# A change to a kernel

A Trainium2 kernel in raw Bass. Each change is traced through the code before it is run; then its result is given, and at the end why.

## The inputs

The reference program's inputs, by name, type and shape:

~~~text
x: float32 [100000, 32]
src: int32 [25000]
dst: int32 [25000]
edge_attr_16: float32 [25000, 16]
edge_weight: float32 [25000]
L0_gnn_kernel: float32 [16, 1024]
L0_gnn_bias: float32 [1024]
L1_gnn_W1: float32 [64, 32]
L1_gnn_b1: float32 [32]
L1_gnn_gamma1: float32 [32]
L1_gnn_beta1: float32 [32]
L1_gnn_W2: float32 [32, 32]
L1_gnn_b2: float32 [32]
L1_gnn_gamma2: float32 [32]
L1_gnn_beta2: float32 [32]
L3_gnn_beta: float32 [1]
L3_gnn_W1: float32 [32, 64]
L3_gnn_b1: float32 [64]
L3_gnn_W2: float32 [64, 32]
L3_gnn_b2: float32 [32]
~~~

## The kernel

This version passes the check below. Parts that the changes do not touch are left out, as marked.

~~~python
import concourse.bass as bass
from concourse import mybir
from contextlib import ExitStack
# ... lines 4 to 9 stand in the diff
P = 128
D = 32
BOND = 16
# ... lines 13 to 18 left out
def gnn(nc, x, src, dst, attr, weight, bond_k, bond_b, w1a, b1a, g1a, be1a, w1b, b1b, g1b, be1b,
        beta3, w3a, b3a, w3b, b3b, out):
    NODES = x.shape[0]
    EDGES = src.shape[0]
    TILES = -(-EDGES // (P * 4)) * 4
    SLOTS = P * TILES
    QUADS = TILES // 4
    FULL_P = EDGES // TILES
    REST = EDGES - FULL_P * TILES
    assert FULL_P == P - 1 and 0 < REST < TILES
    SORT_C = 256
# ... lines 30 to 34 left out
    W_AT, DST_AT, X_AT = BOND, BOND + 1, BOND + 2
    ROW = X_AT + D
    XROW = D + 1
    LOS = -(-NODES // P)
    LO_H = LOS // 2
    LAST_N = LOS * P
    XROWS = 71
    XCH = (NODES // P) // XROWS
    assert XCH * XROWS == NODES // P
    XLEFT = NODES - P * XCH * XROWS
# ... lines 45 to 51 stand in the diff
    ctx = ExitStack()
    with ctx:
        def sb(name, shape, dt=FP32):
            return ctx.enter_context(nc.sbuf_tensor(name, shape, dt))
        def pb(name, shape, dt=FP32):
            return ctx.enter_context(nc.psum_tensor(name, shape, dt))
        def sem(name):
            return ctx.enter_context(nc.semaphore(name))
        def dram(name, shape, dt=FP32):
            return nc.dram_tensor(name, shape, dt, kind="Internal").ap()
# ... lines 62 to 64 left out
        nodes_x = dram("nodes_x", (NODES, XROW))
        x1_table, x2_table, y1_table = (dram(n, (SLOTS, D)) for n in ("x1_table", "x2_table", "y1_table"))
        y2_table, y3_table = (dram(n, (SLOTS, D)) for n in ("y2_table", "y3_table"))
        h_table = dram("h_table", (SLOTS, D))
        rows = sb("rows", [P, TILES, ROW])
        x_src = rows[:, :, X_AT:ROW]
        x_dst_rows = sb("x_dst_rows", [P, TILES, XROW])
        x_dst = x_dst_rows[:, :, 0:D]
        buf_ab = sb("buf_ab", [P, 2, TILES + 2, D])
        wide_a, wide_b, wide_c = buf_ab[:, 0], buf_ab[:, 1], sb("wide_c", [P, TILES + 2, D])
        buf_a, buf_b, buf_c = (w[:, 0:TILES, :] for w in (wide_a, wide_b, wide_c))
        x_state = rows[:, :, :].rearrange("p t r -> p (t r)")[:, 0:TILES * D].rearrange("p (t d) -> p t d", d=D)
        spare = x_dst_rows[:, :, :].rearrange("p t k -> p (t k)")
# ... lines 78 to 84 left out
        early2 = x_dst_rows[:, :, :].rearrange("p t k -> p (t k)")
        cnt, tot, run, turned_last = (early2[:, n * 896:n * 896 + w] for n, w in
                                      enumerate((LOS, LOS, LOS, 7 * P)))
        ones_wide = early2[:, 4 * 896:4 * 896 + LOS]
        attr_in = rows[:, :, :].rearrange("p t r -> p (t r)")[:, 0:TILES * BOND].rearrange(
            "p (t k) -> p t k", k=BOND)
# ... lines 91 to 109 left out
        dst_index = sb("dst_index", [P, TILES], I32)
# ... lines 111 to 147 left out
        mean = sb("mean", [P, TILES])
        var = sb("var", [P, TILES])
        eps_c = sb("eps_c", [P, 1])
# ... lines 151 to 158 stand in the diff
        b1_row = sb("b1_row", [1, P])
        b2_row = sb("b2_row", [1, P])
        bn_par = sb("bn_par", [P, 4, D])
        beta_c = sb("beta_c", [P, 1])
        w3a_bd = sb("w3a_bd", [P, P])
        w3b_bd = sb("w3b_bd", [P, H2])
# ... lines 165 to 168 left out
        idle_row = sb("idle_row", [P, D])
        sums = sb("sums", [P, 2, D])
        bn_mean = sb("bn_mean", [P, D])
# ... lines 172 to 183 stand in the diff
        moves, key_turned = 0, []
        for level in range(1, ID_BITS + 1):
# ... lines 186 to 188 left out
                key_turned += [key_pair[moves % 2], key_pair[(moves + 1 + crossing) % 2]]
                moves += 2
# ... lines 191 to 201 stand in the diff
        for t in range(2):
            r = slice(H2 * t, H2 * t + H2)
            weight_loads += [(w3b_bd[r, D * t:D * t + D], w3b), (b3a_c[r, :], b3a.unsqueeze(1))]
        iotas = sem("iotas")
        ident_made = sem("ident_made")
# ... lines 207 to 210 left out
        packed_done = sem("packed_done")
        rows_stored = sem("rows_stored")
# ... lines 213 to 219 stand in the diff
        sorted_stored = sem("sorted_stored")
        keys_back = sem("keys_back")
# ... lines 222 to 232 left out
        last_known = sem("last_known")
        got_dst = [sem(f"got_dst{c}") for c in range(NC)]
# ... lines 235 to 240 stand in the diff
        h_stored = sem("h_stored")
        count_known = sem("count_known")
# ... lines 243 to 254 left out
        root_ready = sem("root_ready")
        rooted = sem("rooted")
# ... lines 257 to 263 stand in the diff
        hid_done = sem("hid_done")
        exp_ready = sem("exp_ready")
        exp_done = sem("exp_done")
        x_loaded = [sem(f"x_loaded{n}") for n in range(2)]
        x_added = sem("x_added")
        x_stored = [sem(f"x_stored{n}") for n in range(2)]
# ... lines 270 to 277 stand in the diff
                    if q < QUADS:
                        first(q, q % 2)
                    if q:
                        second(q - 1, (q - 1) % 2)
                return
            with eng.Fori(0, LOOPS) as i:
                for j in range(LOOP + 1):
                    if j < LOOP:
                        first(i * LOOP + j, j % 2)
                    if j:
                        second(i * LOOP + j - 1, (j - 1) % 2)
            first(QUADS - 1, (QUADS - 1) % 2)
            second(QUADS - 1, (QUADS - 1) % 2)
# ... lines 291 to 296 left out
        def quad(buf, q):
            return buf[:, bass.ds(q * 4, 4), :].rearrange("p t d -> p (t d)")
        def slots_norm(of, to, sq):
            return [(of[:, a:b], to[:, a:b], sq[:, a:b], mean[:, a:b], var[:, a:b]) for a, b in CHUNKS]
# ... lines 301 to 307 stand in the diff
        def _(sp):
            def by_edge(to, of):
                full = FULL_P * TILES
                yield sp.dma_start(to[0:FULL_P, 0:TILES], of[0:full].rearrange("(p t) k -> p t k", t=TILES))
                yield sp.dma_start(to[FULL_P:P, 0:REST], of[full:EDGES].unsqueeze(0))
            sp.wait_ge(keys_blank, 1)
            for to in (src_raw, key_i):
                for load in by_edge(to[:, :].unsqueeze(2), src.unsqueeze(1)):
                    load.then_inc(src_in, 16)
            sp.wait_ge(edges_blank, 1)
            for to, of in ((attr_in, attr), (key_prev[:, :].unsqueeze(2), weight.unsqueeze(1)),
                           (dst_index[:, :].unsqueeze(2), dst.unsqueeze(1))):
# ... lines 320 to 322 left out
            sp.dma_start(sorted_keys[0:1].unsqueeze(0), zero1[:, :]).then_inc(sorted_stored, 16)
# ... lines 324 to 340 left out
            sp.dma_start(last_left[:, :], node_last[full:NODES].unsqueeze(1)).then_inc(last_back, 16)
# ... lines 342 to 344 left out
            def by_slot(table):
                return table.rearrange("(p t) d -> p t d", p=P)
            sp.wait_ge(zeros_made, 1)
            for table in (y2_table, y3_table):
                for n in range(4):
                    sp.dma_start(table.rearrange("(p t) d -> p (t d)", p=P)[:, n * ZEROS:(n + 1) * ZEROS],
                                 x_ring[0][:, 0:ZEROS]).then_inc(zeros_stored, 16)
# ... lines 352 to 358 stand in the diff
                sp.dma_start(buf_b, by_slot(h_table)).then_inc(h_back, 16)
                sp.wait_ge(state_made, 2)
                sp.dma_start(by_slot(x2_table), x_state).then_inc(state_stored, 16)
                sp.wait_ge(h_put, 16 * vw * 2)
                sp.dma_start(buf_a, by_slot(h_table)).then_inc(h_back, 16)
                sp.wait_ge(state_made, 3)
                sp.dma_start(by_slot(y1_table), buf_c).then_inc(state_stored, 16)
                sp.wait_ge(y_put, 16 * (vw + 2) * 2)
                sp.wait_ge(h_put, 16 * vw * 3)
                sp.dma_start(buf_a, by_slot(h_table)).then_inc(h_back, 16)
                sp.dma_start(buf_c, by_slot(y3_table)).then_inc(y3_back, 16)
                sp.wait_ge(y3_back, 16)
                sp.wait_ge(state_stored, 16 * 3)
            narrow_or_wide(sp, layers)
        @block.scalar
        def _(act):
            act.wait_ge(blocks_blank, 1)
            for to, of in weight_loads:
# ... lines 377 to 379 left out
            def load(c):
                if c >= 2:
                    act.wait_ge(x_stored[c % 2], 16 * (c // 2))
                act.dma_start(x_ring[c % 2][:, :], x_rows(x, c)).then_inc(x_loaded[c % 2], 16)
            def pad(c, ring, tail, padded, to):
# ... lines 385 to 387 left out
                act.activation(padded[:, :, D], tail, ACT.Copy).then_inc(x_padded, 1)
                act.activation(padded[:, :, 0:D], ring, ACT.Copy).then_inc(x_padded, 1)
# ... lines 390 to 392 left out
            padded_rows = nodes_x[0:full].rearrange("(p c r) k -> c p r k", c=XCH, r=XROWS)
            left = x_ring[XCH % 2][0:XLEFT, 0:D]
            load(0)
            act.wait_ge(last_back, 32)
            for c in range(XCH):
                if c + 1 < XCH:
                    load(c + 1)
                pad(c, x_ring[c % 2][:, :].rearrange("p (r d) -> p r d", d=D),
                    last_sb[:, c * XROWS:(c + 1) * XROWS], x_pad[c % 2], padded_rows[c])
                act.wait_ge(x_added, c + 1)
                act.dma_start(x_rows(out, c), x_ring[c % 2][:, :]).then_inc(x_stored[c % 2], 16)
            act.wait_ge(x_stored[XCH % 2], 16 * (XCH // 2))
            act.dma_start(left, x[full:NODES, :]).then_inc(x_loaded[XCH % 2], 16)
            pad(XCH, left.unsqueeze(1), last_left[:, :], x_pad[XCH % 2][0:XLEFT, 0:1],
                nodes_x[full:NODES].unsqueeze(1))
# ... lines 408 to 410 left out
            def square(part):
                act.wait_ge(centred, normed[0] + part + 1)
                of = act_parts[part]
                act.activation(of[2], of[1], ACT.Square).then_inc(squared, 1)
            def root(part):
                act.wait_ge(root_ready, normed[0] + part + 1)
                v = act_parts[part][4]
                act.activation(v, v, ACT.Sqrt, bias=eps_c[:, :], scale=1.0 / D).then_inc(rooted, 1)
            def norm(parts):
                act_parts[:] = parts
                for n in range(len(parts) + 1):
                    if n < len(parts):
                        square(n)
                    if n:
                        root(n - 1)
                normed[0] += len(parts)
            act_parts = []
            def edge_norm():
                for n, (a, b) in enumerate(CHUNKS):
                    act.wait_ge(centred, normed[0] + n + 1)
                    act.activation(buf_b[:, a:b], buf_c[:, a:b], ACT.Square).then_inc(squared, 1)
                act.wait_ge(root_ready, normed[0] + NC)
                act.activation(bn_scale[:, :], bn_scale[:, :], ACT.Sqrt, bias=eps_c[:, :], scale=1.0 / EDGES)\
                    .then_inc(rooted, NC)
                normed[0] += NC
            def copy_turned(stage, blocks):
                def copy(q, s):
                    act.wait_ge(turned, stage * QUADS + q + 1)
                    act.wait_ge(lin_mm, stage * QUADS + q + 1)
                    act.activation(w_t[s][:, 0:blocks, :], ps_t[s][:, 0:blocks, :], ACT.Copy)\
                        .then_inc(copied, 1)
                return copy
            def take(stage):
                def move(q, s):
                    act.wait_ge(lin_mm, stage * QUADS + q + 3)
                    act.activation(quad(buf_c, q), ps_o[s][:, 0, :], ACT.Copy).then_inc(lin_used, 1)
                return move
            def hidden(q, s):
                act.wait_ge(hid_mm, q + 1)
                act.wait_ge(lin_mm, 3 * QUADS + q + 1)
                act.activation(r_t[s][:, :, :], ps_u[s][:, :, 0:P], ACT.Relu, bias=b3a_c[:, :])\
                    .then_inc(hid_done, 1)
            for n in range(2):
                act.wait_ge(x_stored[n], 16 * ((XCH + 2 - n) // 2))
# ... lines 455 to 472 stand in the diff
                norm(live_norm(vw))
                first_then_second(act, copy_turned(1, 2), take(1))
                edge_norm()
                first_then_second(act, copy_turned(2, 1), take(2))
# ... lines 477 to 480 left out
                act.activation(buf_b, buf_b, ACT.Exp).then_inc(exp_done, 1)
                first_then_second(act, copy_turned(3, 1), hidden)
                normed[0] = NC
            narrow_or_wide(act, layers)
        @block.gpsimd
        def _(gp):
            gp.iota(edge_id[:, 0:TILES], pattern=[[1, TILES]], base=0, channel_multiplier=TILES)\
                .then_inc(iotas, 1)
            gp.iota(edge_id[:, TILES:SORT_C], pattern=[[1, SORT_C - TILES]], base=SLOTS,
                    channel_multiplier=SORT_C - TILES).then_inc(iotas, 1)
            gp.iota(slot_id[:, :], pattern=[[1, TILES]], base=0, channel_multiplier=TILES).then_inc(iotas, 1)
            gp.iota(lo_iota[:, :], pattern=[[1, LOS]], base=0, channel_multiplier=0,
                    allow_small_or_imprecise_dtypes=True).then_inc(iotas, 1)
            gp.iota(col_i[:, :], pattern=[[1, SORT_C]], base=0, channel_multiplier=0).then_inc(iotas, 1)
            gp.iota(part_i[:, :], pattern=[[1, 1]], base=0, channel_multiplier=1).then_inc(iotas, 1)
# ... lines 496 to 502 stand in the diff
                             pattern=[[-1, P]], channel_multiplier=1).then_inc(ident_made, 1)
            gp.affine_select(out=ones_full[:, :], in_=ones_full[:, :], compare_op=ALU.is_gt, fill=0.0,
                             base=FULL_P, pattern=[[0, P]], channel_multiplier=-1).then_inc(ident_made, 1)
            def gather(to, table, index, t, signal):
                gp.indirect_dma_start(out=to, out_offset=None, in_=table,
                                      in_offset=bass.IndirectOffsetOnAxis(ap=index[:, t:t + 1], axis=0),
                                      bounds_check=table.shape[0] - 1,
                                      oob_is_err=False).then_inc(signal, 16)
            def scatter(table, index, of, t, signal):
                gp.indirect_dma_start(out=table, in_=of, in_offset=None,
                                      out_offset=bass.IndirectOffsetOnAxis(ap=index[:, t:t + 1], axis=0),
                                      bounds_check=table.shape[0] - 1, oob_is_err=False).then_inc(signal, 16)
            gp.wait_ge(edges_blank, 1)
            gp.wait_ge(src_in, 16 * 4)
            for t in range(TILES):
                gather(packed[:, t, X_AT:ROW], x, src_raw, t, got_xs)
            gp.wait_ge(rows_stored, 16)
            gp.wait_ge(src_known, 1)
            for t in range(TILES):
                gather(rows[:, t, :], edge_rows, row_index, t, got_rows)
            gp.wait_ge(dst_known, 1)
# ... lines 524 to 530 stand in the diff
            gp.wait_ge(count_known, 1)
            def layers(vw):
                gathers, puts_h, puts_y = [0], [0], [0]
                def at_live(buf, table):
                    for j in range(1, 1 + vw):
                        gather(buf[:, j, :], table, live_last, j, got_live)
                def put_h():
                    puts_h[0] += 1
                    gp.wait_ge(h_made, puts_h[0])
                    for j in range(1, 1 + vw):
                        scatter(h_table, live_slot, wide_b[:, j, :], j, h_put)
                    gp.wait_ge(h_put, 16 * vw * puts_h[0])
                def put_y(table):
                    puts_y[0] += 1
                    gp.wait_ge(y_made, puts_y[0])
                    for j in range(vw + 2):
                        scatter(table, live_y, wide_b[:, j, :], j, y_put)
                    gp.wait_ge(y_put, 16 * (vw + 2) * puts_y[0])
                gp.wait_ge(last_listed, 1)
                at_live(x_live, x1_table)
                gp.wait_ge(slot_listed, 1)
                put_h()
                gp.wait_ge(state_stored, 16 * 2)
                at_live(x_live, x2_table)
                put_h()
                gp.wait_ge(state_stored, 16 * 3)
                at_live(wide_b, y1_table)
                gp.wait_ge(y_listed, 1)
                put_y(y2_table)
                at_live(wide_b, y2_table)
                put_y(y3_table)
                at_live(wide_b, y3_table)
                put_h()
                for n in range(2):
                    gp.wait_ge(x_stored[n], 16 * ((XCH + 2 - n) // 2))
                for t in range(TILES):
                    if t % 4 == 0:
                        gp.wait_ge(lin_used, 3 * QUADS + t // 4 + 3)
                    scatter(out, tail_index, x_state[:, t, :], t, out_rows)
                gp.wait_ge(out_rows, 16 * TILES)
            narrow_or_wide(gp, layers)
        @block.vector
        def _(v):
            steps = [0]
            def step(ins):
                steps[0] += 1
                ins.then_inc(dve_step, 1)
            def settle():
                v.wait_ge(dve_step, steps[0])
            def link(ins):
                step(ins)
                settle()
            small = [0]
            def pe_does():
                small[0] += 1
                v.sem_inc(to_pe, 1)
                v.wait_ge(from_pe, small[0])
            def over_t(a, n):
                return a.unsqueeze(1).to_broadcast([P, n, D])
            step(v.memset(key_i[:, :], NODES))
            step(v.memset(src_raw[:, :], NODES))
            settle()
            v.sem_inc(keys_blank, 1)
            step(v.memset(attr_in, 0.0))
            step(v.memset(key_prev[:, :], 0.0))
            step(v.memset(dst_index[:, :], 0))
            step(v.memset(packed, 0.0))
            settle()
            v.sem_inc(edges_blank, 1)
            step(v.memset(zero1[:, :], 0.0))
# ... lines 601 to 611 stand in the diff
            link(v.tensor_copy(key_a[:, :], key_i[:, :]))
            step(v.tensor_scalar(key_b[:, :], key_a[:, :], -1.0, float(HALF - 1), ALU.mult, ALU.add))
            step(v.tensor_scalar(key_t[:, :], key_a[:, :], float(HALF), None, ALU.is_lt))
# ... lines 615 to 617 left out
            settle()
# ... lines 619 to 634 left out
            step(v.tensor_copy(packed[:, :, 0:BOND], attr_in))
            step(v.tensor_copy(packed[:, :, W_AT], key_prev[:, :]))
            step(v.tensor_copy(packed[:, :, DST_AT], dst_index[:, :]))
            settle()
            v.sem_inc(packed_done, 1)
# ... lines 640 to 673 left out
            v.sem_inc(sorted_done, 1)
# ... lines 675 to 691 left out
            v.sem_inc(src_known, 1)
# ... lines 693 to 741 left out
            v.sem_inc(last_made, 1)
            v.wait_ge(weights_in, 16 * len(weight_loads))
# ... lines 744 to 747 left out
            for c in range(XCH):
# ... lines 749 to 751 left out
                v.sem_inc(x_added, 1)
# ... lines 753 to 755 left out
            v.sem_inc(x_added, 1)
# ... lines 757 to 759 left out
            v.sem_inc(zeros_made, 1)
# ... lines 761 to 764 left out
            v.sem_inc(dst_known, 1)
            normed = [0]
            def centre(parts, n):
                of, to, _, m, _ = parts[n]
                link(v.tensor_reduce(out=m, in_=of, op=ALU.add, axis=AX.X))
                link(v.tensor_scalar(m, m, 1.0 / D, None, ALU.mult))
                link(v.tensor_tensor(to, of, bcast(m, D), ALU.subtract))
                v.sem_inc(centred, 1)
            def spread(parts, n):
                v.wait_ge(squared, normed[0] + n + 1)
                link(v.tensor_reduce(out=parts[n][4], in_=parts[n][2], op=ALU.add, axis=AX.X))
                v.sem_inc(root_ready, 1)
            def scale(parts, n):
                _, to, _, _, var_n = parts[n]
                v.wait_ge(rooted, normed[0] + n + 1)
                link(v.reciprocal(var_n, var_n))
                link(v.scalar_tensor_tensor(to, to, 0.0, bcast(var_n, D), ALU.max, ALU.mult))
# ... lines 782 to 796 left out
            def batch_norm(n, to):
                over_edges(buf_c)
                link(v.tensor_scalar(bn_mean[:, :], ps_small[:, 0:D], 1.0 / EDGES, None, ALU.mult))
                for a, b in CHUNKS:
                    link(v.tensor_tensor(buf_c[:, a:b], buf_c[:, a:b], over_t(bn_mean[:, :], b - a), ALU.subtract))
                    v.sem_inc(centred, 1)
                v.wait_ge(squared, normed[0] + NC)
                over_edges(buf_b)
                link(v.tensor_copy(bn_scale[:, :], ps_small[:, 0:D]))
                v.sem_inc(root_ready, NC)
                v.wait_ge(rooted, normed[0] + NC)
                normed[0] += NC
                link(v.reciprocal(bn_scale[:, :], bn_scale[:, :]))
                link(v.tensor_tensor(bn_scale[:, :], bn_scale[:, :], bn_par[:, 2 * n, :], ALU.mult))
                link(v.tensor_tensor(buf_c, buf_c, over_t(bn_scale[:, :], TILES), ALU.mult))
                link(v.tensor_tensor(buf_c, buf_c, over_t(bn_par[:, 2 * n + 1, :], TILES), ALU.add))
                link(v.tensor_scalar(to, buf_c, 0.0, None, ALU.max))
            def group_prefix(buf, largest=False, live_sums=False):
# ... lines 815 to 825 left out
                settle()
# ... lines 827 to 834 left out
                settle()
# ... lines 836 to 842 left out
            def tails_back(to, of):
                link(v.tensor_tensor(to[:, :, :], of[:, :, :], bcast(is_tail[:, :], D), ALU.mult))
                for d in range(D):
                    step(v.tensor_tensor_scan(to[:, ::-1, d], not_tail[:, ::-1], to[:, ::-1, d], 0.0,
                                              op0=ALU.mult, op1=ALU.add))
                settle()
                carry_back()
                for d in range(D):
# ... lines 851 to 888 stand in the diff
            settle()
            link(v.tensor_tensor(live[:, :], live[:, :], var[:, :], ALU.mult))
            link(v.tensor_reduce(out=mean[:, 0:1], in_=live[:, :], op=ALU.add, axis=AX.X))
            link(v.tensor_copy(wide[:, :], mean[:, 0:1].to_broadcast([P, D])))
# ... lines 893 to 902 stand in the diff
                link(v.tensor_tensor(work, payload, live[:, :], ALU.mult))
                link(v.scalar_tensor_tensor(work, var[:, :], float(1 << bits), work, ALU.mult, ALU.add))
# ... lines 905 to 911 left out
            def list_live(vw):
                entries = slice(1, 1 + vw)
# ... lines 914 to 917 left out
                settle()
# ... lines 919 to 922 left out
                settle()
                link(v.scalar_tensor_tensor(live_last[:, entries], live_empty[:, entries], float(NOWHERE), part,
                                            ALU.mult, ALU.add))
                v.sem_inc(last_listed, 1)
# ... lines 927 to 931 left out
                v.sem_inc(slot_listed, 1)
# ... lines 933 to 947 left out
                link(v.tensor_copy(wide[:, :], own_tail[:, 0:1].to_broadcast([P, D])))
# ... lines 949 to 953 left out
                link(v.tensor_tensor(live_ids[:, entries], part, live_empty[:, entries], ALU.subtract))
# ... lines 955 to 973 left out
                v.sem_inc(y_listed, 1)
# ... lines 975 to 977 left out
            def layers(vw):
# ... lines 979 to 985 left out
                v.wait_ge(h_stored, 16)
                v.wait_ge(state_kept, 1)
                v.wait_ge(state_stored, 16)
# ... lines 989 to 991 left out
                v.sem_inc(h_made, 1)
                v.wait_ge(h_back, 16)
                v.sem_inc(input_ready, 1)
                v.wait_ge(lin_used, 2 * QUADS + 2)
                batch_norm(0, buf_a)
                v.sem_inc(input_ready, 1)
                v.wait_ge(lin_used, 3 * QUADS + 2)
# ... lines 999 to 1001 left out
                v.sem_inc(state_made, 1)
                live_arrived()
                layer_norm(live_norm(vw))
                v.sem_inc(h_made, 1)
# ... lines 1006 to 1008 left out
                v.sem_inc(state_made, 1)
                for turn in range(2):
# ... lines 1011 to 1017 left out
                    v.sem_inc(y_made, 1)
                live_arrived()
                link(v.tensor_tensor(x_live[:, entries], x_live[:, entries], wide_b[:, entries], ALU.add))
                v.wait_ge(state_stored, 16 * 3)
                layer_norm(live_norm(vw))
                v.sem_inc(h_made, 1)
# ... lines 1024 to 1029 left out
                group_prefix(buf_c, largest=True)
                tails_back(buf_d, buf_c)
                link(v.tensor_tensor(buf_b, buf_b, buf_d, ALU.subtract))
                v.sem_inc(exp_ready, 1)
                v.wait_ge(exp_done, 1)
                link(v.tensor_tensor(buf_a, buf_a, buf_b, ALU.mult))
                group_prefix(buf_a)
                group_prefix(buf_b)
                link(v.tensor_scalar(buf_b, buf_b, 1e-30, None, ALU.max))
                link(v.reciprocal(buf_b, buf_b))
                link(v.tensor_tensor(buf_a, buf_a, buf_b, ALU.mult))
                v.sem_inc(input_ready, 1)
                def add_quad(q, s):
                    v.wait_ge(lin_mm, 3 * QUADS + q + 3)
                    v.tensor_tensor(quad(x_state, q), quad(x_state, q), ps_o[s][:, 0, :], ALU.add)\
                        .then_inc(lin_used, 1)
                first_then_second(v, add_quad, lambda q, s: None)
                v.wait_ge(lin_used, 4 * QUADS + 2)
# ... lines 1048 to 1050 left out
        @block.tensor
        def _(pe):
# ... lines 1053 to 1056 left out
            def turn_keys(keys):
                asked()
                pe.transpose(ps_t[0][:, 0, :], keys[:, 0:P], ident[:, :])
                pe.transpose(ps_t[0][:, 1, :], keys[:, P:2 * P], ident[:, :]).then_inc(from_pe, 1)
            def turn_wide(a):
                asked()
                pe.transpose(ps_small[0:D, :], a, ident[:, :]).then_inc(from_pe, 1)
            def turn_back(a):
                asked()
                pe.transpose(ps_small[:, 0:D], a, ident[0:D, 0:D]).then_inc(from_pe, 1)
            def group_carry(buf, last=TILES - 1):
                turn_wide(buf[:, last, :])
# ... lines 1069 to 1077 left out
            def turn(stage, *bufs):
                def one(q, s):
                    pe.wait_ge(copied, stage * QUADS + q + 1)
                    for n, buf in enumerate(bufs):
                        last = pe.transpose(ps_t[s][:, n, :], quad(buf, q), ident[:, :])
                    last.then_inc(turned, 1)
# ... lines 1084 to 1102 stand in the diff
                pe.matmul(ps_o[s][:, 0, :], w_t[s][:, 0, :], w1s_bd[:, :], start=False, stop=False)
                pe.matmul(ps_o[s][:, 0, :], w_t[s][:, 1, :], w1d_bd[:, :], start=False, stop=True)\
                    .then_inc(lin_mm, 1)
            def second_products(q, s):
                ready(2, q)
                pe.matmul(ps_o[s][:, 0, :], ones[0:1, :], b2_row[:, :], start=True, stop=False)
                pe.matmul(ps_o[s][:, 0, :], w_t[s][:, 0, :], w2_bd[:, :], start=False, stop=True)\
                    .then_inc(lin_mm, 1)
            def mlp_products(q, s):
                ready(3, q)
                pe.wait_ge(hid_done, q + 1)
                for u in range(2):
                    r = slice(64 * u, 64 * u + 64)
                    last = pe.matmul(ps_u[s][:, u, 0:P], w3a_bd[r, :], w_t[s][r, 0, :], start=True, stop=True)
                last.then_inc(hid_mm, 1)
                pe.wait_ge(hid_done, q + 3)
                pe.matmul(ps_o[s][:, 0, :], ones[0:1, :], b3b_row[:, :], start=True, stop=False)
                for u in range(2):
                    last = pe.matmul(ps_o[s][:, 0, H2 * u:H2 * u + H2], r_t[s][:, u, :], w3b_bd[:, :],
                                     start=False, stop=u == 1)
# ... lines 1123 to 1129 stand in the diff
            turn_wide(wide[:, :])
            def count(t, s, start=False, stop=False):
                pe.wait_ge(hot_made, 2 * t + 2)
                for h in range(2):
                    last = pe.matmul(ps_o[h][:, :, :].rearrange("p a b -> p (a b)")[:, 0:LO_H], hot_hi[s][:, :],
                                     hot_lo[s][:, h * LO_H:(h + 1) * LO_H], start=start, stop=stop)
                last.then_inc(hot_used, 1)
# ... lines 1137 to 1144 left out
            pe.sem_inc(counted, 1)
            asked()
            for h in range(2):
                part = cnt[:, h * LO_H:(h + 1) * LO_H]
                pe.matmul(ps_u[0][:, h, 0:LO_H], upper[:, :], part, start=True, stop=True)
                last = pe.matmul(ps_u[1][:, h, 0:LO_H], ones[:, :], part, start=True, stop=True)
            last.then_inc(from_pe, 1)
            asked()
            for b in range(-(-LOS // P)):
                w = min(P, LOS - b * P)
                last = pe.transpose(ps_t[b // 4][0:w, b % 4, :], run[:, b * P:b * P + w], ident[:, :])
            last.then_inc(from_pe, 1)
            pe.wait_ge(weights_in, 16 * len(weight_loads))
# ... lines 1158 to 1168 stand in the diff
            pe.wait_ge(count_known, 1)
            def layers(vw):
                turn_wide(wide[:, :])
                turn_back(carry_t[:, 1:P + 1])
                turn_wide(wide[:, :])
                pe.wait_ge(input_ready, NC + 1)
                first_then_second(None, turn(1, buf_a, buf_b), pair_products)
                over_edges()
                over_edges()
                pe.wait_ge(input_ready, NC + 2)
                first_then_second(None, turn(2, buf_a), second_products)
                over_edges()
                over_edges()
                group_carry(buf_c)
                group_carry(buf_c)
                for _ in range(2):
                    group_carry(wide_b, vw + 1)
                group_carry(buf_c)
                tail_carry(buf_d)
                group_carry(buf_a)
                group_carry(buf_b)
                pe.wait_ge(input_ready, NC + 3)
                first_then_second(None, turn(3, buf_a), mlp_products)
# ... lines 1192 to 1194 left out
def kernel(**inputs):
    import numpy as np
    import concourse.bacc as bacc
# ... lines 1198 to 1205 stand in the diff
             "L1_gnn_gamma2", "L1_gnn_beta2", "L3_gnn_beta", "L3_gnn_W1", "L3_gnn_b1", "L3_gnn_W2", "L3_gnn_b2"]
    nc = bacc.Bacc("TRN2", target_bir_lowering=False, num_devices=1)
    arrays, args = {}, []
    for name in names:
        arrays[f"in_{name}"] = a[name]
        args.append(nc.dram_tensor(f"in_{name}", a[name].shape, mb.dt.from_np(a[name].dtype),
                                   kind="ExternalInput").ap())
    args.append(nc.dram_tensor("out_x", a["x"].shape, mb.dt.float32, kind="ExternalOutput").ap())
    gnn(nc, *args)
    return run(nc, [arrays], core_ids=[0]).results[0]["out_x"]
~~~

## The check

Each version is built for the chip and then run in the instruction-level simulator with its race detector on. The run must end, and the outputs must be finite and agree with the reference within bounds. A version can fail by a data race, a semaphore race, a deadlock, NaN or inf, wrong values, a read of memory that it has not written, or a refusal by the build. The simulator fills memory that was never written with NaN and refuses most reads of bytes that still belong to an earlier tile.

## Change 1, to the kernel above

~~~diff
--- before.py
+++ after.py
@@ -4,6 +4,7 @@
 FP32 = mybir.dt.float32
 I32 = mybir.dt.int32
 F16 = mybir.dt.float16
+BF16 = mybir.dt.bfloat16
 ALU = mybir.AluOpType
 ACT = mybir.ActivationFunctionType
 AX = mybir.AxisListType
@@ -45,7 +46,11 @@
     HOT = 4
     HOT_LOOP = 28
     LOOP = 8
-    NC = -(-TILES // 32)
+    CHUNK = 28
+    NC = -(-TILES // CHUNK)
+    PARTS = 3
+    BLOCKS = BOND * D // P
+    PER_BLOCK = BOND // BLOCKS
     LOOPS = QUADS // LOOP
     ZEROS = TILES * D // 4
     assert LOOPS * LOOP == QUADS - 1
@@ -151,8 +156,10 @@
         ident = sb("ident", [P, P])
         ones = sb("ones", [P, P])
         ones_full = sb("ones_full", [P, P])
-        bond_w = sb("bond_w", [P, BOND * D])
-        bond_bd = sb("bond_bd", [P, P])
+        ident_half = sb("ident_half", [P, P], BF16)
+        spread_k = sb("spread_k", [PARTS * BOND, BLOCKS * P], BF16)
+        bond_w = sb("bond_w", [P, BLOCKS, D])
+        bond_bias = sb("bond_bias", [D, D])
         w1s_bd = sb("w1s_bd", [P, P])
         w1d_bd = sb("w1d_bd", [P, P])
         w2_bd = sb("w2_bd", [P, P])
@@ -172,12 +179,22 @@
         bn_scale = sb("bn_scale", [P, D])
         w_t = [sb(f"w_t{n}", [P, 2, P]) for n in range(2)]
         r_t = [sb(f"r_t{n}", [P, 2, P]) for n in range(2)]
-        prod = sb("prod", [P, 2, BOND * D])
+        norm_t = [sb(f"norm_t{n}", [P, 4 * P]) for n in range(2)]
         x_ring = [sb("x_ring0", [P, XROWS * D]),
                   buf_ab[:, :, :, :].rearrange("p a t d -> p (a t d)")[:, TILES * ROW:TILES * ROW + XROWS * D]]
         ps_t = [pb(f"ps_t{n}", [P, 4, P]) for n in range(2)]
         ps_u = [pb(f"ps_u{n}", [P, 2, BOND * D]) for n in range(2)]
         ps_o = [pb(f"ps_o{n}", [P, 4, P]) for n in range(2)]
+        bond_t = [w_t[n][:, :, :].rearrange("p a b -> p (a b)").bitcast(BF16)[0:PARTS * BOND, :]
+                  for n in range(2)]
+        ps_bond = [ps_o[n][:, 2:4, :].rearrange("p a b -> p (a b)").bitcast(BF16)[0:PARTS * BOND, :]
+                   for n in range(2)]
+        pairs = x_ring[0][:, 0:4 * 4 * P].rearrange("p (h b s) -> p h b s", h=2, b=2)
+        REPEATED = TILES * PARTS * BOND // 2
+        norm_again = [wide_b.rearrange("p t d -> p (t d)")[:, REPEATED + n * 4 * P:REPEATED + (n + 1) * 4 * P]
+                      for n in range(2)]
+        bond_parts = wide_b.rearrange("p t d -> p (t d)").bitcast(BF16)[:, 0:TILES * PARTS * BOND]\
+            .rearrange("p (t n k) -> p t n k", n=PARTS, k=BOND)
         ps_key = ps_t[0][:, 0:2, :].rearrange("p a b -> p (a b)")
         ps_small = ps_t[1][:, 0, :]
         key_pair = (key_a, key_b)
@@ -191,11 +208,12 @@
             moves += level + (level < ID_BITS)
         key_sorted = key_pair[moves % 2]
         weight_loads = [(bn_par[:, n, :], p.partition_broadcast(P)) for n, p in enumerate((g1a, be1a, g1b, be1b))]
-        weight_loads.append((beta_c[:, :], beta3.partition_broadcast(P)))
+        weight_loads += [(beta_c[:, :], beta3.partition_broadcast(P)),
+                         (bond_w[:, :, :], bond_k.rearrange("p (b i) -> p b i", i=D)), (bond_bias[:, :], bond_b)]
         for t in range(4):
             r = slice(32 * t, 32 * t + 32)
             weight_loads += [
-                (bond_w[r, :], bond_k), (bond_bd[r, r], bond_b), (w1s_bd[r, r], w1a[0:D, :]),
+                (w1s_bd[r, r], w1a[0:D, :]),
                 (w1d_bd[r, r], w1a[D:2 * D, :]), (w2_bd[r, r], w1b), (b1_row[0:1, r], b1a.unsqueeze(0)),
                 (b2_row[0:1, r], b1b.unsqueeze(0)), (b3b_row[0:1, r], b3b.unsqueeze(0)),
                 (w3a_bd[r, H2 * (t % 2):H2 * (t % 2) + H2], w3a)]
@@ -213,7 +231,6 @@
         weights_in = sem("weights_in")
         blocks_blank = sem("blocks_blank")
         dve_step = sem("dve_step")
-        bond_step = sem("bond_step")
         to_pe = sem("to_pe")
         from_pe = sem("from_pe")
         sorted_done = sem("sorted_done")
@@ -235,6 +252,7 @@
         got_xs = sem("got_xs")
         state_made = sem("state_made")
         state_stored = sem("state_stored")
+        state_spread = sem("state_spread")
         state_kept = sem("state_kept")
         zeros_made = sem("zeros_made")
         zeros_stored = sem("zeros_stored")
@@ -257,7 +275,12 @@
         input_ready = sem("input_ready")
         turned = sem("turned")
         copied = sem("copied")
-        bond_mm = sem("bond_mm")
+        repeated = sem("repeated")
+        parts_made = sem("parts_made")
+        bond_copied = sem("bond_copied")
+        bond_spread = sem("bond_spread")
+        pairs_made = sem("pairs_made")
+        pairs_used = sem("pairs_used")
         lin_mm = sem("lin_mm")
         lin_used = sem("lin_used")
         hid_mm = sem("hid_mm")
@@ -270,8 +293,7 @@
         out_rows = sem("out_rows")
         final_made = sem("final_made")
         block = ctx.enter_context(nc.Block())
-        CHUNKS = [(t, min(t + 32, TILES)) for t in range(0, TILES, 32)]
-        STEPS = 5
+        CHUNKS = [(t, min(t + CHUNK, TILES)) for t in range(0, TILES, CHUNK)]
         def first_then_second(eng, first, second):
             if eng is None:
                 for q in range(QUADS + 1):
@@ -301,7 +323,7 @@
         def live_norm(vw):
             cols = slice(1, 1 + vw)
             return [(x_live[:, cols], wide_b[:, cols], wide_c[:, cols], live_t[:, cols], live_empty[:, cols])]
-        NORM0 = slots_norm(x_dst, buf_a, buf_b)
+        NORM0 = slots_norm(x_dst, buf_a, buf_c)
         def bcast(a, n):
             return a.unsqueeze(len(a.shape)).to_broadcast(list(a.shape) + [n])
         @block.sync
@@ -352,7 +374,7 @@
             sp.wait_ge(input_ready, NC)
             sp.dma_start(by_slot(h_table), buf_a).then_inc(h_stored, 16)
             sp.wait_ge(state_made, 1)
-            sp.dma_start(by_slot(x1_table), buf_c).then_inc(state_stored, 16)
+            sp.dma_start(by_slot(x1_table), buf_a).then_inc(state_stored, 16)
             sp.wait_ge(count_known, 1)
             def layers(vw):
                 sp.wait_ge(h_put, 16 * vw)
@@ -455,18 +477,32 @@
             act.sem_inc(copied, 2)
             act.sem_inc(hid_done, 2)
             act_parts[:] = NORM0
-            copy = copy_turned(0, 1)
-            for n in range(NC + 3):
-                if n < NC:
-                    square(n)
-                if 1 <= n <= NC:
-                    root(n - 1)
-                if n >= 3:
-                    for q in range(CHUNKS[n - 3][0] // 4, CHUNKS[n - 3][1] // 4):
-                        copy(q, q % 2)
+            def copy_bond_and_norm(q, s):
+                act.wait_ge(turned, q + 1)
+                act.wait_ge(lin_mm, q + 1)
+                act.activation(bond_t[s], ps_bond[s], ACT.Copy).then_inc(bond_copied, 1)
+                act.activation(norm_t[s][:, :], ps_t[s][:, :, :].rearrange("p a b -> p (a b)"), ACT.Copy)\
+                    .then_inc(copied, 1)
+            def repeat(q, s):
+                if q >= 2:
+                    act.wait_ge(turned, q - 1)
+                act.activation(norm_again[s].rearrange("p (t k j) -> p t k j", k=PER_BLOCK, j=D),
+                               buf_a[:, 4 * q:4 * q + 4, :].unsqueeze(2).to_broadcast([P, 4, PER_BLOCK, D]),
+                               ACT.Copy).then_inc(repeated, 1)
+            act.wait_ge(parts_made, 1)
+            for n, (a, b) in enumerate(CHUNKS):
+                square(n)
+                root(n)
+                act.wait_ge(input_ready, n + 1)
+                for q in range(a // 4, b // 4):
+                    repeat(q, q % 2)
+                    copy_bond_and_norm(q, q % 2)
+                    if q:
+                        take(0)(q - 1, (q - 1) % 2)
+            take(0)(QUADS - 1, (QUADS - 1) % 2)
             normed[0] += NC
-            act.wait_ge(state_made, 1)
-            act.activation(x_state, buf_c, ACT.Copy).then_inc(state_kept, 1)
+            act.wait_ge(state_spread, 1)
+            act.activation(x_state, buf_b, ACT.Copy).then_inc(state_kept, 1)
             act.wait_ge(count_known, 1)
             def layers(vw):
                 norm(slots_norm(x_state, buf_a, buf_c))
@@ -496,7 +532,17 @@
             gp.memset(ident[:, :], 0.0).then_inc(ident_made, 1)
             gp.memset(ones_full[:, :], 1.0).then_inc(ident_made, 1)
             gp.memset(upper[:, :], 1.0).then_inc(ident_made, 1)
-            gp.wait_ge(ident_made, 3)
+            gp.memset(ident_half[:, :], 0.0).then_inc(ident_made, 1)
+            gp.memset(spread_k[:, :], 0.0).then_inc(ident_made, 1)
+            gp.wait_ge(ident_made, 5)
+            gp.affine_select(out=ident_half[:, :], in_=ident_half[:, :], compare_op=ALU.not_equal, fill=1.0,
+                             base=0, pattern=[[-1, P]], channel_multiplier=1).then_inc(ident_made, 1)
+            for n in range(PARTS):
+                gp.wait_ge(ident_made, 6 + n)
+                gp.affine_select(out=spread_k[:, :].rearrange("p (k j) -> p k j", j=D),
+                                 in_=spread_k[:, :].rearrange("p (k j) -> p k j", j=D),
+                                 compare_op=ALU.not_equal, fill=1.0, base=-n * BOND,
+                                 pattern=[[-1, BOND], [0, D]], channel_multiplier=1).then_inc(ident_made, 1)
             gp.affine_select(out=upper[:, :], in_=upper[:, :], compare_op=ALU.is_ge, fill=0.0, base=0,
                              pattern=[[1, P]], channel_multiplier=-1).then_inc(ident_made, 1)
             gp.affine_select(out=ident[:, :], in_=ident[:, :], compare_op=ALU.not_equal, fill=1.0, base=0,
@@ -524,7 +570,7 @@
             for n in range(2):
                 gp.wait_ge(padded_stored[n], 16 * ((XCH + 2 - n) // 2))
             for t in range(TILES):
-                gather(x_dst_rows[:, t, :], nodes_x, dst_index, t, got_dst[t // 32])
+                gather(x_dst_rows[:, t, :], nodes_x, dst_index, t, got_dst[t // CHUNK])
             gp.wait_ge(h_stored, 16)
             gp.wait_ge(zeros_stored, 16 * 8)
             gp.wait_ge(state_stored, 16)
@@ -601,11 +647,10 @@
             step(v.memset(ones[:, :], 1.0))
             step(v.memset(eps_c[:, :], LN_EPS))
             step(v.memset(ones_wide, 1.0))
-            for t in (bond_bd, w1s_bd, w1d_bd, w2_bd, w3a_bd, w3b_bd):
+            for t in (w1s_bd, w1d_bd, w2_bd, w3a_bd, w3b_bd):
                 step(v.memset(t[:, :], 0.0))
             settle()
             v.sem_inc(blocks_blank, 1)
-            v.sem_inc(bond_step, STEPS)
             v.sem_inc(lin_used, 2)
             v.wait_ge(iotas, 6)
             v.wait_ge(src_in, 16 * 4)
@@ -851,38 +896,34 @@
                     step(v.scalar_tensor_tensor(to[:, :, d], from_next[:, :], carry[:, d:d + 1], to[:, :, d],
                                                 ALU.mult, ALU.add))
                 settle()
-            def bond_quad(q, s):
+            step(v.tensor_copy(bond_parts[:, :, 0], rows[:, :, 0:BOND]))
+            settle()
+            for n in range(1, PARTS):
+                link(v.tensor_tensor(rows[:, :, 0:BOND], rows[:, :, 0:BOND], bond_parts[:, :, n - 1], ALU.subtract))
+                link(v.tensor_copy(bond_parts[:, :, n], rows[:, :, 0:BOND]))
+            v.sem_inc(parts_made, 1)
+            v.wait_ge(zeros_stored, 16 * 8)
+            v.sem_inc(pairs_made, 2)
+            def pairs_quad(q, s):
+                v.wait_ge(copied, q + 3)
                 for h in range(2):
-                    t = q * 4 + 2 * h
-                    done = STEPS * q + STEPS + 2 * h
-                    v.wait_ge(bond_mm, q * 2 + h + 1)
-                    v.tensor_tensor(prod[:, :, :].rearrange("p t (k i) -> p t k i", k=BOND),
-                                    ps_u[h][:, :, :].rearrange("p t (k i) -> p t k i", k=BOND),
-                                    bcast(rows[:, bass.ds(t, 2), 0:BOND], D), ALU.mult).then_inc(bond_step, 1)
-                    v.wait_ge(bond_step, done + 1)
-                    v.tensor_reduce(out=buf_c[:, bass.ds(t, 2), :],
-                                    in_=prod[:, :, :].rearrange("p t (k i) -> p t i k", k=BOND),
-                                    op=ALU.add, axis=AX.X).then_inc(bond_step, 1)
-                    v.wait_ge(bond_step, done + 2)
-                v.wait_ge(lin_mm, q + 3)
-                v.tensor_tensor(quad(buf_c, q), quad(buf_c, q), ps_o[s][:, 0, :], ALU.add)\
-                    .then_inc(bond_step, 1)
-                v.wait_ge(bond_step, STEPS * q + 2 * STEPS)
-            for n in range(NC + 3):
-                if n < NC:
-                    a, b = CHUNKS[n]
-                    v.wait_ge(got_dst[n], 16 * (b - a))
-                    centre(NORM0, n)
-                if 1 <= n <= NC:
-                    spread(NORM0, n - 1)
-                if 2 <= n <= NC + 1:
-                    scale(NORM0, n - 2)
-                    v.sem_inc(input_ready, 1)
-                if n >= 3:
-                    for q in range(CHUNKS[n - 3][0] // 4, CHUNKS[n - 3][1] // 4):
-                        bond_quad(q, q % 2)
+                    v.wait_ge(bond_spread, 2 * q + h + 1)
+                    if h:
+                        v.wait_ge(lin_mm, q + 2)
+                    else:
+                        v.wait_ge(pairs_used, q)
+                    v.tensor_tensor(pairs[:, h], ps_u[h][:, :, :],
+                                    norm_t[s][:, :].unsqueeze(1).to_broadcast([P, 2, 4 * P]), ALU.mult)\
+                        .then_inc(pairs_made, 1)
+            for n, (a, b) in enumerate(CHUNKS):
+                v.wait_ge(got_dst[n], 16 * (b - a))
+                centre(NORM0, n)
+                spread(NORM0, n)
+                scale(NORM0, n)
+                v.sem_inc(input_ready, 1)
+                for q in range(a // 4, b // 4):
+                    pairs_quad(q, q % 2)
             normed[0] += NC
-            v.sem_inc(lin_used, QUADS)
             link(v.tensor_copy(dst_last[:, :], x_dst_rows[:, :, D]))
             step(v.tensor_scalar(live[:, :], dst_last[:, :], float(SLOTS), None, ALU.is_lt))
             step(v.tensor_scalar(var[:, :], src_index[:, :], float(NODES), None, ALU.is_lt))
@@ -893,10 +934,13 @@
             pe_does()
             link(v.tensor_reduce(out=mean[0:D, 0:1], in_=ps_small[0:D, :], op=ALU.max, axis=AX.X))
             link(v.tensor_copy(count_i[:, :], mean[0:D, 0:1]))
+            v.wait_ge(lin_used, QUADS + 2)
             group_prefix(buf_c)
-            tails_back(buf_b, buf_c)
-            link(v.tensor_tensor(buf_c, x_src, buf_b, ALU.add))
+            v.wait_ge(h_stored, 16)
+            link(v.tensor_tensor(buf_a, x_src, buf_c, ALU.add))
             v.sem_inc(state_made, 1)
+            tails_back(buf_b, buf_a)
+            v.sem_inc(state_spread, 1)
             v.sem_inc(count_known, 1)
             def to_live(payload, bits, vw):
                 work = key_b[:, 0:TILES]
@@ -1084,19 +1128,38 @@
                 return one
             def ready(stage, q):
                 pe.wait_ge(copied, stage * QUADS + q + 3)
-                if stage:
-                    pe.wait_ge(lin_used, stage * QUADS + q + 1)
+                pe.wait_ge(lin_used, stage * QUADS + q + 1)
+            def turn_bond_and_norm(q, s):
+                pe.wait_ge(repeated, q + 1)
+                pe.wait_ge(copied, q + 1)
+                for t in range(4):
+                    pe.transpose(ps_bond[s][:, t * P:(t + 1) * P],
+                                 bond_parts[:, 4 * q + t].rearrange("p n k -> p (n k)"), ident_half[:, :])
+                for t in range(4):
+                    last = pe.transpose(ps_t[s][:, t, :], norm_again[s][:, t * P:(t + 1) * P], ident[:, :])
+                last.then_inc(turned, 1)
             def bond_products(q, s):
+                pe.wait_ge(bond_copied, q + 1)
+                for h in range(2):
+                    pe.wait_ge(pairs_made, 2 * q + h + 1)
+                    for b in range(2):
+                        block = 2 * h + b
+                        last = pe.matmul(ps_u[h][:, b, :], spread_k[:, block * P:(block + 1) * P], bond_t[s],
+                                         start=True, stop=True)
+                    last.then_inc(bond_spread, 1)
                 ready(0, q)
+                for t in range(4):
+                    pe.matmul(ps_o[s][:, 0, D * t:D * t + D], norm_t[s][0:D, t * P:(t + 1) * P], bond_bias[:, :],
+                              start=t == 0, stop=False)
+                if q + 1 < QUADS:
+                    turn_bond_and_norm(q + 1, 1 - s)
                 for h in range(2):
-                    pe.wait_ge(bond_step, STEPS * q + 1 + 2 * h)
-                    for t in range(2):
-                        r = slice(32 * (2 * h + t), 32 * (2 * h + t) + 32)
-                        last = pe.matmul(ps_u[h][:, t, :], w_t[s][r, 0, :], bond_w[r, :], start=True, stop=True)
-                    last.then_inc(bond_mm, 1)
-                pe.wait_ge(bond_step, STEPS * q)
-                pe.matmul(ps_o[s][:, 0, :], w_t[s][:, 0, :], bond_bd[:, :], start=True, stop=True)\
-                    .then_inc(lin_mm, 1)
+                    pe.wait_ge(pairs_made, 2 * q + h + 3)
+                    for t in range(4):
+                        for b in range(2):
+                            last = pe.matmul(ps_o[s][:, 0, D * t:D * t + D], pairs[:, h, b, t * P:(t + 1) * P],
+                                             bond_w[:, 2 * h + b, :], start=False, stop=h + b + t == 5)
+                    last.then_inc(lin_mm if h else pairs_used, 1)
             def pair_products(q, s):
                 ready(1, q)
                 pe.matmul(ps_o[s][:, 0, :], ones[0:1, :], b1_row[:, :], start=True, stop=False)
@@ -1123,7 +1186,7 @@
                 last.then_inc(lin_mm, 1)
             pe.sem_inc(lin_mm, 2)
             pe.sem_inc(hot_used, HOT)
-            pe.wait_ge(ident_made, 6)
+            pe.wait_ge(ident_made, 12)
             for n in range(2 * PART_TURNS):
                 turn_keys(key_turned[n])
             turn_wide(wide[:, :])
@@ -1158,11 +1221,10 @@
             asked()
             pe.matmul(ps_small[:, 0:D], rb3a_w[:, :], w3b_bd[0:H2, 0:D], start=True, stop=False)
             pe.matmul(ps_small[:, 0:D], ones[0:1, :], b3b_row[:, 0:D], start=False, stop=True).then_inc(from_pe, 1)
-            def turn_ready(q, s):
-                if q * 4 % 32 == 0:
-                    pe.wait_ge(input_ready, q * 4 // 32 + 1)
-                turn(0, buf_a)(q, s)
-            first_then_second(None, turn_ready, bond_products)
+            pe.wait_ge(parts_made, 1)
+            turn_bond_and_norm(0, 0)
+            for q in range(QUADS):
+                bond_products(q, q % 2)
             turn_wide(wide[:, :])
             group_carry(buf_c)
             tail_carry(buf_b)
@@ -1198,8 +1260,8 @@
     from concourse import mybir as mb
     from concourse.bass_utils import run_bass_kernel_spmd as run
     a = {k: np.ascontiguousarray(v) for k, v in inputs.items()}
-    a["L0_gnn_kernel"] = np.ascontiguousarray(a["L0_gnn_kernel"].reshape(16, 32, 32).transpose(2, 0, 1)
-                                              .reshape(32, 512))
+    a["L0_gnn_kernel"] = np.ascontiguousarray(a["L0_gnn_kernel"].reshape(4, 4, 32, 32).transpose(1, 3, 0, 2)
+                                              .reshape(128, 128))
     a["L0_gnn_bias"] = np.ascontiguousarray(a["L0_gnn_bias"].reshape(32, 32).T)
     names = ["x", "src", "dst", "edge_attr_16", "edge_weight", "L0_gnn_kernel", "L0_gnn_bias",
              "L1_gnn_W1", "L1_gnn_b1", "L1_gnn_gamma1", "L1_gnn_beta1", "L1_gnn_W2", "L1_gnn_b2",
~~~

### Trace

1. Diff inventory, in order.
   - BF16 is added; CHUNK is 28; NC, PARTS=3, BLOCKS=4 and PER_BLOCK=4 are set.
   - `bond_bd`, `prod` and the old `bond_w` go. `ident_half`, `spread_k`, a smaller `bond_w`, `bond_bias` and `norm_t` come in.
   - New views: `bond_t` on `w_t`, `ps_bond` on `ps_o` blocks 2 and 3, `pairs` on `x_ring[0]`, `norm_again` and `bond_parts` on `wide_b`.
   - Weight loads change; `bond_step` and `bond_mm` go; `state_spread` and seven-odd pipeline semaphores arrive.
   - NORM0 squares into `buf_c`; the x1 store reads `buf_a`.
   - The ACT, DVE and PE stage-0 loops are rewritten; the state is formed before `tails_back`.
   - The host relays out the bond kernel.

2. Shapes. The layout is consistent with NODES=100000 (781 = 11·71) and EDGES=25000. These give TILES=196, QUADS=49 (6·8+1), FULL_P=127 and REST=108, and they are used as sample numbers. NC is 7 under both chunk sizes, and 7 chunks of 28 tiles hold 7 quads each. `wide_b` has 198·32=6336 words. `bond_parts` takes 4704 and the two `norm_again` take 512 each, ending at 5728. `pairs` takes 2048 of 2272. SBUF falls: 6656 bytes go and 6016 come, so space closes.

3. Pool setup. Five memsets, then `wait_ge(ident_made, 5)`; `ident_half` makes 6; the three `spread_k` passes wait for 6, 7 and 8 and reach 9; upper, ident and ones_full make 12. PE waits for 12. The select leaves zeros except where p−16n−k = 0, giving one row per part and k, repeated over j. All waits are met by one engine's complete prefix.

4. Mathematics. The host gives rows (k local, j) and columns (block, i). `norm_again` repeats x four times, so after the transpose partition 32k+j holds x_j. `spread_k` copies attribute k onto that row, summing three bf16 parts. `pairs` is the product, and contracting it with `bond_w[:, 2h+b, :]` gives the sum over k and j. Bias uses `norm_t[s][0:D]` against `bond_bias` in (j, i) order. Values agree.

5. PSUM legality. `ps_bond` is 512 bf16 in 256 words; each transpose writes 128 adjacent elements on a 4-byte boundary in the input's dtype, the case the Trainium skill's PSUM page says lands correctly. Does that transpose destroy the sums in its bank? The page says it clears the bits. It runs before the group's `start=t == 0`, while the other bank holds the open group. Columns for t=1 to 3 then have clear bits and overwrite; later matmuls add. `stop` fires only at h=1, b=1, t=3.

6. First trips. PE turns quad 0 after `repeated`=1. ACT copies when turned=1 and lin_mm=2 (≥1). PE sees bond_copied=1 and pairs_made=2, writes both `ps_u`, needs copied≥3 (2+1) and lin_used≥1. It turns quad 1 after repeated=2, which ACT reaches without a take. DVE makes pairs_made 3 and 4 with pairs_used≥0 and lin_mm≥2. PE raises pairs_used to 1 and lin_mm to 3. ACT's take(0) waits for exactly lin_mm 3.

7. Chunk edge, possible cycle. At q=6 PE issues spread matmuls and bias, then waits for repeated=8. ACT has finished take(5), which needs lin_mm=8 (2+6), and waits at `square(1)`. DVE must finish pairs 6: copied 9 is present, bond_spread 13 and 14 were raised before the PE stall, pairs_used=6 and lin_mm=8 come from q=5. DVE moves on to centre(1), spread and scale; ACT squares and roots, and repeat(7) follows. No cycle. At q=48 no further turn is issued, and the trailing take(48) meets lin_mm=51.

8. Slot reuse in a middle trip q. `ps_t` turn needs copied q+1, hence copy q−2. `norm_again` needs turned q−1, hence turn q−2. `norm_t` and `bond_t` need lin_mm q+1, hence products q−2, which themselves needed DVE's pairs of q−2. `ps_u[h]` needs pairs_made 2q+h+1, exactly the read by q−1. `pairs` half 0 needs pairs_used q, and half 1 needs lin_mm q+2, both being the products of q−1.

9. The bank shared by take and ps_bond. Turn(q+1) writes `ps_o[1-s]`, which take(q−1) reads. `ready(0, q)` asks lin_used≥q+1, which covers takes only to q−2. Is take(q−1) open? `wait_ge(repeated, q + 2)` needs repeat(q+1), and ACT issues it after take(q−1). The skill's PSUM page calls ScalarE's queue strict FIFO, and its increments fire on instruction completion. The later completion therefore orders the read; this leans on ACT order rather than on its own semaphore.

10. `ps_bond` read against accumulation. Bias matmuls wait copied q+3, raised by the norm copy that follows the bond copy; PE also waited bond_copied first. The DVE reads `ps_u`, separate banks. PSUM stays at 2+4+2 banks.

11. `buf_c` now carries squares and results. Square(1) touches tiles 28 to 55 while take(6) touches 24 to 27; spread of a chunk finishes before root_ready, which ACT awaited before any take there. `group_prefix(buf_c)` waits lin_used 51, all 49 takes. PE's later `turn_wide` into `ps_t[1]` follows copied for all quads.

12. `wide_b` against `x_ring[1]`. The ring starts at word 9800 of `buf_ab`, which is `wide_b` word 3464, so `bond_parts` overlaps it to 4704. DVE writes `bond_parts` without a printed wait for `x_stored[1]`; ACT has one, DVE's would lie in lines 757 to 759, left out just before `zeros_made`. That gap leaves some risk but no printed fault. `pairs` itself is guarded by `wait_ge(zeros_stored, 16 * 8)`.

13. State order. `buf_a` is rewritten after h_stored. All slots of one source share `x_src`, so adding it before spreading the tail value gives the former `x_state`. Only the last slot of a group matters in x1, as the `live_last` name indicates. ACT copies `buf_b` after state_spread, and layers wait for state_kept and state_stored. The PE order, `group_carry(buf_c)` then `tail_carry(buf_b)`, still matches.

14. Weighing. Counts, space, bits and values close. The riskiest printed access is the bf16 transpose into the bank take(q−1) reads, closed by `pe.wait_ge(repeated, q + 1)` through ACT's order. The unseen wait for `x_stored[1]` is the main residual doubt. The forecast is a pass.

Verdict before the run: it passes the check (chance of passing: 73 in 100).

### Result

The version passed the check.

## Why change 1 passed

A near version failed with a data race:

~~~text
RaceCondition: Single-core race (core 0)
READ(norm_t0) without proper synchronization with prior op WRITE(norm_t0) which is Activation instruction #104, but this READ is only synchronized with Activation instructions through #103.
Prior Instruction I-308 : ACT Activation out=[dt.float32@norm_t0_set:[[512, 128], [1, 512]]] in=[dt.float32@ps_t0_set:[[512, 128], [1, 512]], 0, 1, 0] func=ActivationFunctionType.Copy  update:S[copied]++1
[cut]
~~~

From that version to this one:

~~~diff
--- before.py
+++ after.py
@@ -906,4 +906,5 @@
             v.sem_inc(pairs_made, 2)
             def pairs_quad(q, s):
+                v.wait_ge(copied, q + 3)
                 for h in range(2):
                     v.wait_ge(bond_spread, 2 * q + h + 1)
~~~

The riskiest handoff is `norm_t[s]`. ACT's `copy_bond_and_norm` runs two copies in order: the one into `bond_t[s]` raises `bond_copied`, then the one into `norm_t[s]` raises `copied`. PE starts the spread matmuls after `pe.wait_ge(bond_copied, q + 1)` and raises `bond_spread` before it reaches `ready(0, q)`. So `bond_spread` proves only the first copy.

DVE multiplies `ps_u[h]` by `norm_t[s]`. Its `v.wait_ge(copied, q + 3)` orders that read: `act.sem_inc(copied, 2)` makes q + 3 mean the copy of quad q is complete. PE's bias matmuls have the same cover through `ready(0, q)`.

The near version lacks just this wait. Its message says a READ of `norm_t0` is synchronized only through Activation #103, while #104 writes it from `ps_t0` and raises `copied`. That fits the two copies being #103 and #104. The reader's line is cut, but it is likely the `pairs_quad` multiply, since the wait added there is the whole difference. The deciding rule comes from the message: a read must be ordered after the completion of the writing instruction. Which semaphore proves it comes from the code. Nothing here was run on a chip.

The trace in hindsight. The forecast was right, but no step tests the deciding read. Step 8 covers overwriting `norm_t`; step 10 gives `copied` q+3 only for the bias matmuls; step 7 merely notes "copied 9 is present" (6+3, correct). Step 6 lists DVE's needs and omits `copied` 3 for quad 0.

Step 1 is false in "seven-odd pipeline semaphores": six are added (`repeated`, `parts_made`, `bond_copied`, `bond_spread`, `pairs_made`, `pairs_used`) besides `state_spread`.

Steps 5 to 11 otherwise recount correctly, including the bank order of step 9. Step 12 rested on left-out lines for `x_stored[1]`; the run reported no race there in the simulator, which settles nothing about the chip.

To carry over. When one engine makes two copies with separate semaphores and a third engine waits on work derived from the first, check that each reader of the second copy waits on that copy's own semaphore, with its initial credit counted, or on something else that proves it complete, such as a later completion of the copying engine.
